# A change to a kernel

A Trainium2 kernel in raw Bass. Each change is traced through the code before it is run; then its result is given, and at the end why.

## The inputs

The reference program's inputs, by name, type and shape:

~~~text
dense_ctx: float32 [512, 16]
ids: int32 [512, 32]
tbl_0: float32 [125000, 32]
tbl_1: float32 [125000, 32]
tbl_2: float32 [1250, 32]
tbl_3: float32 [125000, 32]
tbl_4: float32 [1250, 32]
tbl_5: float32 [1250, 32]
tbl_6: float32 [1000, 32]
tbl_7: float32 [1250, 32]
tbl_8: float32 [1000, 32]
tbl_9: float32 [12500, 32]
tbl_10: float32 [1250, 32]
tbl_11: float32 [125000, 32]
tbl_12: float32 [1000, 32]
tbl_13: float32 [125000, 32]
tbl_14: float32 [125000, 32]
tbl_15: float32 [125000, 32]
tbl_16: float32 [1000, 32]
tbl_17: float32 [1000, 32]
tbl_18: float32 [12500, 32]
tbl_19: float32 [1000, 32]
tbl_20: float32 [1250, 32]
tbl_21: float32 [1000, 32]
tbl_22: float32 [1000, 32]
tbl_23: float32 [1000, 32]
tbl_24: float32 [1000, 32]
tbl_25: float32 [1000, 32]
tbl_26: float32 [1250, 32]
tbl_27: float32 [12500, 32]
tbl_28: float32 [1250, 32]
tbl_29: float32 [1000, 32]
tbl_30: float32 [1000, 32]
tbl_31: float32 [1250, 32]
W_top1: float32 [272, 512]
b_top1: float32 [512]
W_top2: float32 [512, 256]
b_top2: float32 [256]
W_top3: float32 [256, 1]
L0_rec_W0: float32 [1024, 128]
L0_rec_W1: float32 [4096, 128]
~~~

## The kernel

This version passes the check below. Lines that stand in the diff are not repeated here, as marked.

~~~python
from contextlib import ExitStack
import concourse.bass as bass
from concourse import mybir
FP32 = mybir.dt.float32
INT32 = mybir.dt.int32
ALU = mybir.AluOpType
ACT = mybir.ActivationFunctionType
P = 128
B, F, D = 512, 32, 32
J = 128
CTX = 16
N1, N2 = 512, 256
T = B // P
# ... lines 14 to 29 stand in the diff
    with ExitStack() as ctx:
        def sbuf(name, shape, dt=FP32):
            return ctx.enter_context(nc.sbuf_tensor(name, shape, dt))
        def sem(name):
# ... lines 34 to 61 stand in the diff
        top2 = sbuf("top2", [P, M1, N2])
        top3 = sbuf("top3", [P, M2])
        bias1 = sbuf("bias1", [P, M1])
# ... lines 65 to 84 stand in the diff
        blocks_cleared = sem("blocks_cleared")
# ... lines 86 to 108 stand in the diff
        wide_packed = sem("wide_packed")
        x_summed = sem("x_summed")
        x_saved = sem("x_saved")
        h1_summed = sem("h1_summed")
        h1_ready = sem("h1_ready")
        h2_summed = sem("h2_summed")
        h2_ready = sem("h2_ready")
        y_summed = sem("y_summed")
# ... lines 117 to 136 stand in the diff
                    (top1[:, :, :], w_top1[0:2 * J, :].rearrange("(k p) n -> p k n", p=P)),
                    (top1_ctx[:, :], w_top1[2 * J:2 * J + CTX, :]),
                    (top2[:, :, :], w_top2.rearrange("(k p) n -> p k n", p=P)),
                    (top3[:, :], w_top3.rearrange("(k p) n -> p (k n)", p=P)),
                    (bias1[:, :], b_top1.rearrange("(k p) -> p k", p=P)),
                    (bias2[:, :], b_top2.rearrange("(k p) -> p k", p=P)),
                ):
                    sp.dma_start(dst, src).then_inc(tower_loaded, 16)
            with sp.Fori(0, T) as t:
                sp.wait_ge(quad_saved_act, t * NQ + NQ)
# ... lines 147 to 153 stand in the diff
            sp.wait_ge(y_stored, 16)
        @block.gpsimd
        def _(pool):
            nc.gpsimd.memset(ident[:, :], 0.0).then_inc(ident_cleared, 1)
            pool.wait_ge(ident_cleared, 1)
            nc.gpsimd.affine_select(out=ident[:, :], in_=ident[:, :], compare_op=ALU.not_equal, fill=1.0,
                                    base=0, pattern=[[-1, P]], channel_multiplier=1).then_inc(ident_ready, 1)
            pool.wait_ge(ids_loaded, 16)
            for t in range(T):
                if t:
                    pool.wait_ge(rows_turned, t)
                for f in range(F):
                    pool.indirect_dma_start(rows[:, f * D:(f + 1) * D], None, tables[f],
                                            bass.IndirectOffsetOnAxis(idx[:, t, f:f + 1], 0)
                                            ).then_inc(gathered, 16)
# ... lines 169 to 297 stand in the diff
                for i in range(m):
# ... lines 299 to 309 stand in the diff
            def save_x(t):
                act.wait_ge(x_summed, t + 1)
                nc.scalar.copy(inter[:, :, :], ps_x).then_inc(x_saved, 1)
            act.wait_ge(tower_loaded, 16 * 7)
            form_squares(0)
            for k in range(NQ):
                save_quad(0, k)
            with act.Fori(1, T) as t:
                form_squares(t)
# ... lines 319 to 327 stand in the diff
            def mm(*args, **kw):
# ... lines 329 to 410 stand in the diff
                        mm(ps_h1[:, m, :], top1[:, 0, cols], inter[:, 0, :], start=True, stop=False)
                        mm(ps_h1[:, m, :], top1[:, 1, cols], inter[:, 1, :], start=False, stop=False)
# ... lines 413 to 440 stand in the diff
    import concourse.bacc as bacc
    from concourse.bass_utils import run_bass_kernel_spmd
    nc = bacc.Bacc("TRN2", target_bir_lowering=False, num_devices=1)
    arrays = {}
    def dram(name):
        a = np.ascontiguousarray(inputs[name])
        arrays["in_" + name] = a
        return nc.dram_tensor("in_" + name, a.shape, mybir.dt.from_np(a.dtype), kind="ExternalInput").ap()
    tables = [dram(f"tbl_{f}") for f in range(F)]
    args = {name: dram(name) for name in ("dense_ctx", "ids", "W_top1", "b_top1", "W_top2", "b_top2", "W_top3",
                                          "L0_rec_W0", "L0_rec_W1")}
    out = nc.dram_tensor("out", (B, 1), FP32, kind="ExternalOutput").ap()
    build(nc, args["dense_ctx"], args["ids"], tables, args["W_top1"], args["b_top1"], args["W_top2"],
          args["b_top2"], args["W_top3"], args["L0_rec_W0"], args["L0_rec_W1"], out)
    result = run_bass_kernel_spmd(nc, [arrays], core_ids=[0])
    return result.results[0]["out"]
~~~

## The check

Each version is built for the chip and then run in the instruction-level simulator with its race detector on. The run must end, and the outputs must be finite and agree with the reference within bounds. A version can fail by a data race, a semaphore race, a deadlock, NaN or inf, wrong values, a read of memory that it has not written, or a refusal by the build. The simulator fills memory that was never written with NaN and refuses most reads of bytes that still belong to an earlier tile.

## Change 1, to the kernel above

~~~diff
--- before.py
+++ after.py
@@ -14,16 +14,18 @@
 Q = P // D
 G = P // Q
 HALF = F // 2
-S = HALF // 2
-PAIRS = HALF * (HALF - 1) // 2
-ROW = S * HALF
-WRAP = HALF + S
+F4 = F // 4
+NEXT = F4 // 2
+WRAP = F4 + NEXT
+NEAR = 4 * F4 * (F4 - 1) // 2
+SQ = F4 * F4
+FAR = 2 * SQ
+PAIRS = NEAR + FAR
 CROSS = HALF * HALF
-FW = CROSS + F
+LW = SQ + CROSS + F
 BANK = 512
 QUAD = BANK // P
 NQ = G // QUAD
-F8 = F // Q
 HPB = BANK // J
 M1, M2 = N1 // P, N2 // P
 def build(nc, dense_ctx, ids, tables, w_top1, b_top1, w_top2, b_top2, w_top3, w0, w1, out):
@@ -34,28 +36,33 @@
             return ctx.enter_context(nc.semaphore(name))
         idx = sbuf("idx", [P, T, F], INT32)
         rows = sbuf("rows", [P, F * D])
-        fields = sbuf("fields", [P, 2, WRAP, G])
+        fields = sbuf("fields", [P, 4, WRAP, G])
         diag_blocks = sbuf("diag_blocks", [P, G, Q, F])
-        pairs = sbuf("pairs", [P, G, 2, ROW])
+        pairs = sbuf("pairs", [P, G, PAIRS])
         squares = sbuf("squares", [P, G * 2 * F])
         squares_v = squares[:, :].rearrange("p (g k f) -> p g k f", g=G, k=2)
-        sums = sbuf("sums", [P, 2 * F * P + 2 * F8 * P + F * P])
-        at = 2 * F * P
-        tri = sums[:, 0:at].rearrange("p (c h x) -> p c h x", c=2, h=F)
-        packed = sums[:, at:at + 2 * F8 * P].rearrange("p (k f x) -> p k f x", k=2, f=F8)
-        at += 2 * F8 * P
+        sums = sbuf("sums", [P, (F + HALF + 2 * F4 + F) * P])
+        at = F * P
+        near = sums[0:NEAR, 0:at].rearrange("p (h x) -> p h x", h=F)
+        far = sums[:, at:at + HALF * P].rearrange("p (h x) -> p h x", h=HALF)
+        at += HALF * P
+        packed = sums[:, at:at + 2 * F4 * P].rearrange("p (k f x) -> p k f x", k=2, f=F4)
+        at += 2 * F4 * P
         wide = sums[0:2 * F, at:at + F * P].rearrange("p (h x) -> p h x", h=F)
-        moved = sums[:, at:at + F * P].rearrange("p (c h r) -> p c h r", c=2, h=HALF)
-        left = sums[:, 0:F * FW].rearrange("p (h w) -> p h w", h=F)
-        sq_cols = sums[:, F * FW:F * FW + F8 * P].rearrange("p (f r) -> p f r", f=F8)
         w1_sb = sbuf("w1_sb", [P, F, J])
-        w0_sb = sbuf("w0_sb", [P, F8, J])
+        w0_sb = sbuf("w0_sb", [P, F4, J])
         w0_t = squares[:, 0:F * F].rearrange("p (a c) -> p a c", a=F)
-        w0_wrap = squares[:, F * F:F * F + F * WRAP].rearrange("p (k a c) -> p k a c", k=2, a=HALF)
-        w_pair = sbuf("w_pair", [P, 2, ROW])
-        w_cross = sbuf("w_cross", [P, FW])
-        v_pair = sbuf("v_pair", [P, 2, F, J])
-        v_square = sbuf("v_square", [P, F8, J])
+        w0_wrap = squares[:, F * F:F * F + F * WRAP].rearrange("p (u a c) -> p u a c", u=4, a=F4)
+        w_near = sbuf("w_near", [P, NEAR])
+        w_rest = sbuf("w_rest", [P, FAR + CROSS + F])
+        v_near = sbuf("v_near", [P, F, J])
+        v_far = sbuf("v_far", [P, HALF, J])
+        v_square = sbuf("v_square", [P, F4, J])
+        moved_near = sbuf("moved_near", [P, F, NEAR])
+        late = sbuf("late", [P, F4 * P])
+        moved_far = [part.rearrange("p (h r) -> p h r", h=F4)
+                     for part in (sums[:, F * LW:F * LW + F4 * P], late[:, :])]
+        moved_square = squares[:, 0:F4 * P].rearrange("p (f r) -> p f r", f=F4)
         ident = sbuf("ident", [P, P])
         top1 = sbuf("top1", [P, 2, N1])
         top1_ctx = sbuf("top1_ctx", [CTX, N1])
@@ -65,20 +72,39 @@
         bias2 = sbuf("bias2", [P, M2])
         dense = sbuf("dense", [P, T, CTX])
         dense_t = sbuf("dense_t", [CTX, T, P])
-        inter = sbuf("inter", [P, 2, P])
-        hid1 = sbuf("hid1", [P, M1, P])
-        hid2 = sbuf("hid2", [P, M2, P])
+        inter = late[:, 0:2 * P].rearrange("p (k x) -> p k x", k=2)
+        hid1 = late[:, 2 * P:(2 + M1) * P].rearrange("p (m x) -> p m x", m=M1)
+        hid2 = late[:, (2 + M1) * P:(2 + M1 + M2) * P].rearrange("p (m x) -> p m x", m=M2)
         y_row = sbuf("y_row", [1, B])
         psum = ctx.enter_context(nc.psum_tensor("psum", [P, 8, BANK], FP32))
         quad_banks = [[psum[:, 2 * kind + n, :].rearrange("p (x h) -> p h x", h=F) for n in range(2)]
                       for kind in range(3)]
         ps_x = psum[:, 6, 0:2 * P].rearrange("p (k x) -> p k x", k=2)
-        ps_h2 = psum[:, 6, 2 * P:4 * P].rearrange("p (m x) -> p m x", m=M2)
         ps_h1 = psum[:, 7, :].rearrange("p (m x) -> p m x", m=M1)
-        ps_y = psum[0:1, 7, 0:P]
+        ps_h2 = psum[:, 7, 0:M2 * P].rearrange("p (m x) -> p m x", m=M2)
+        ps_y = psum[0:1, 7, M2 * P:(M2 + 1) * P]
+        def view(flat, start, *dims):
+            return bass.AP(flat.tensor, flat.offset + start, [flat.ap[0], *dims])
+        def left_at(h, a, c):
+            a, c = min(a, c), max(a, c)
+            second = h >= HALF
+            if a < HALF <= c:
+                at = SQ + a * HALF + c - HALF
+            elif c < HALF:
+                at = a * F4 + c - F4
+            else:
+                at = SQ + CROSS + F + (a - HALF) * F4 + c - HALF - F4
+            return h * LW + at - second * SQ
+        def squares_at(h):
+            return h * LW + SQ + CROSS - (h >= HALF) * SQ
+        def others(quarter):
+            half = quarter // 2
+            return ((4 * half + 1 - quarter) * F4, F4), ((1 - half) * HALF, HALF)
+        def near_row(s, quarter, i):
+            return (s - 1) * F + quarter * (F4 if s < NEXT else F4 // 2) + i
         ids_loaded = sem("ids_loaded")
         w0_loaded = sem("w0_loaded")
-        w1_loaded = sem("w1_loaded")
+        w1_loaded = [sem(f"w1_loaded{n}") for n in range(4)]
         tower_loaded = sem("tower_loaded")
         ident_cleared = sem("ident_cleared")
         ident_ready = sem("ident_ready")
@@ -86,23 +112,28 @@
         gathered = sem("gathered")
         rows_turned = sem("rows_turned")
         fields_ready = sem("fields_ready")
-        blocks_ready = sem("blocks_ready")
-        pairs_ready = sem("pairs_ready")
+        products_ready = sem("products_ready")
         squares_ready = sem("squares_ready")
         w0_turned = sem("w0_turned")
         w0_t_saved = sem("w0_t_saved")
         dense_turned = sem("dense_turned")
         dense_saved = sem("dense_saved")
+        w_rest_ready = sem("w_rest_ready")
         w0_wrapped = sem("w0_wrapped")
-        w_cross_ready = sem("w_cross_ready")
-        w_pair_ready = sem("w_pair_ready")
+        w_near_ready = sem("w_near_ready")
+        near_cleared = sem("near_cleared")
         left_formed = sem("left_formed")
         left_saved = sem("left_saved")
-        moved_ready = sem("moved_ready")
+        moved_far_ready = sem("moved_far_ready")
+        moved_near_ready = sem("moved_near_ready")
         squares_copied = sem("squares_copied")
-        sq_cols_ready = sem("sq_cols_ready")
+        moved_square_ready = sem("moved_square_ready")
         v_formed = sem("v_formed")
         v_saved = sem("v_saved")
+        v_turned = sem("v_turned")
+        v_added = sem("v_added")
+        v_square_turned = sem("v_square_turned")
+        v_square_saved = sem("v_square_saved")
         quad_formed = sem("quad_formed")
         quad_saved_act = sem("quad_saved_act")
         quad_saved_dve = sem("quad_saved_dve")
@@ -117,20 +148,18 @@
         y_saved = sem("y_saved")
         y_stored = sem("y_stored")
         block = ctx.enter_context(nc.Block())
-        NV = 2 * F // HPB + 2
+        NF, NN = HALF // HPB, F // HPB
         PACKS = 16 * 2 * Q
-        def v_order(k):
-            n = HALF // HPB
-            step, k = divmod(k, 2 * n)
-            half, k = divmod(k, n)
-            return half, ((half + step) % 2) * HALF + k * HPB
+        w0_v = w0.rearrange("(r f c) j -> r c f j", r=Q, f=F4)
         @block.sync
         def _(sp):
             sp.dma_start(idx[:, :, :], ids.rearrange("(t p) f -> p t f", p=P)).then_inc(ids_loaded, 16)
-            w0_v = w0.rearrange("(r f c) j -> r c f j", r=Q, f=F8)
-            for r in range(Q):
+            for r in (0, 1):
                 sp.dma_start(w0_sb[r * F:(r + 1) * F, :, :], w0_v[r]).then_inc(w0_loaded, 16)
-            sp.dma_start(w1_sb[:, :, :], w1.rearrange("(h m) j -> m h j", m=J)).then_inc(w1_loaded, 16)
+            w1_v = w1.rearrange("(h m) j -> m h j", m=J)
+            for n in range(4):
+                part = slice(n * F4, (n + 1) * F4)
+                sp.dma_start(w1_sb[:, part, :], w1_v[:, part, :]).then_inc(w1_loaded[n], 16)
             with nc.allow_non_contiguous_dma(reason="a few hundred biases"):
                 for dst, src in (
                     (dense[:, :, :], dense_ctx.rearrange("(t p) c -> p t c", p=P)),
@@ -147,7 +176,7 @@
                 for kind in range(2):
                     for r in range(Q):
                         sp.dma_start(packed[r * F:(r + 1) * F, kind, :, :],
-                                     wide[kind * F:(kind + 1) * F, r * F8:(r + 1) * F8, :]
+                                     wide[kind * F:(kind + 1) * F, r * F4:(r + 1) * F4, :]
                                      ).then_inc(wide_packed, 16)
             sp.wait_ge(y_saved, T)
             sp.dma_start(out.rearrange("b o -> o b"), y_row[:, :]).then_inc(y_stored, 16)
@@ -169,129 +198,169 @@
         @block.vector
         def _(dve):
             nc.vector.memset(diag_blocks[:, :, :, :], 0.0).then_inc(blocks_cleared, 1)
+            nc.vector.memset(moved_near[:, :, :], 0.0).then_inc(near_cleared, 1)
             dve.wait_ge(w0_t_saved, 1)
             swapped = w0_t.rearrange("p a c -> p c a")
-            nc.vector.tensor_tensor(
-                w_cross[:, 0:CROSS].rearrange("p (a c) -> p a c", a=HALF),
-                w0_t[:, 0:HALF, HALF:F], swapped[:, 0:HALF, HALF:F], ALU.add)
-            nc.vector.tensor_copy(w_cross[:, CROSS:FW], squares[:, 0:F * F:F + 1]).then_inc(w_cross_ready, 1)
-            for half in range(2):
-                own = slice(half * HALF, (half + 1) * HALF)
-                first = slice(half * HALF, half * HALF + S)
-                nc.vector.tensor_tensor(w0_wrap[:, half, :, 0:HALF], w0_t[:, own, own], swapped[:, own, own],
-                                        ALU.add)
-                last = nc.vector.tensor_tensor(w0_wrap[:, half, :, HALF:WRAP], w0_t[:, own, first],
-                                               swapped[:, own, first], ALU.add)
+            for at, first, second in ((0, (0, F4), (F4, HALF)), (SQ, (0, HALF), (HALF, F)),
+                                      (SQ + CROSS + F, (HALF, HALF + F4), (HALF + F4, F))):
+                a, c = slice(*first), slice(*second)
+                n = (a.stop - a.start) * (c.stop - c.start)
+                nc.vector.tensor_tensor(w_rest[:, at:at + n].rearrange("p (a c) -> p a c", a=a.stop - a.start),
+                                        w0_t[:, a, c], swapped[:, a, c], ALU.add)
+            nc.vector.tensor_copy(w_rest[:, SQ + CROSS:SQ + CROSS + F], squares[:, 0:F * F:F + 1]
+                                  ).then_inc(w_rest_ready, 1)
+            quarter_step = (F4 * (F + 1), 4)
+            for at, n in ((0, F4), (F4, NEXT)):
+                last = nc.vector.tensor_tensor(
+                    w0_wrap[:, :, :, at:at + n], view(squares[:, :], 0, quarter_step, (F, F4), (1, n)),
+                    view(squares[:, :], 0, quarter_step, (1, F4), (F, n)), ALU.add)
             last.then_inc(w0_wrapped, 1)
             dve.wait_ge(w0_wrapped, 1)
+            for s in range(1, NEXT + 1):
+                n = F4 if s < NEXT else F4 // 2
+                start = near_row(s, 0, 0)
+                last = nc.vector.tensor_copy(
+                    w_near[:, start:start + 4 * n].rearrange("p (u i) -> p u i", u=4),
+                    view(squares[:, :], F * F + s, (F4 * WRAP, 4), (WRAP + 1, n)))
+            last.then_inc(w_near_ready, 1)
+            left = sums[:, 0:F * LW]
+            def left_view(h, a, c, steps):
+                here = left_at(h, a, c)
+                return view(left, here, *((left_at(h + x, a + y, c + z) - here, n) for (x, y, z), n in steps))
+            dve.wait_ge(near_cleared, 1)
             for half in range(2):
-                for s in range(1, S + 1):
-                    start = F * F + half * HALF * WRAP + s
-                    last = nc.vector.tensor_copy(w_pair[:, half, (s - 1) * HALF:s * HALF],
-                                                 squares[:, start:start + (HALF - 1) * (WRAP + 1) + 1:WRAP + 1])
-            last.then_inc(w_pair_ready, 1)
-            dve.wait_ge(left_saved, F // 2)
-            for half in range(2):
-                other, third = (HALF, 1) if half == 0 else (1, HALF)
-                base = half * HALF * FW
-                def products(i, k, n):
-                    start = base + i * FW + k * other
-                    step = FW + other
-                    v = sums[:, start:start + n * step].rearrange("p (i w) -> p w i", w=step)
-                    return v[:, 0:(HALF - 1) * third + 1:third, :]
-                for s in range(1, S + 1):
-                    for i, j, n in ((0, s, HALF - s), (HALF - s, 0, s)):
-                        last = nc.vector.tensor_tensor(
-                            moved[:, half, :, (s - 1) * HALF + i:(s - 1) * HALF + i + n],
-                            products(i, j, n), products(j, i, n), ALU.add)
-            last.then_inc(moved_ready, 1)
+                dve.wait_ge(left_saved, (half + 1) * F // 4)
+                i, j, c = half * HALF, half * HALF + F4, (1 - half) * HALF
+                for n in range(2):
+                    dst = moved_far[n][:, :, half * SQ:(half + 1) * SQ].rearrange("p h (i j) -> p h i j", i=F4)
+                    last = nc.vector.tensor_tensor(
+                        dst,
+                        left_view(i, j, c + n * F4, (((0, 0, 1), F4), ((1, 0, 0), F4), ((0, 1, 0), F4))),
+                        left_view(j, i, c + n * F4, (((0, 0, 1), F4), ((0, 1, 0), F4), ((1, 0, 0), F4))), ALU.add)
+                last.then_inc(moved_far_ready, 1)
+                for quarter in (2 * half, 2 * half + 1):
+                    for s in range(1, NEXT + 1):
+                        runs = ((0, s, F4 - s), (F4 - s, 0, s)) if s < NEXT else ((0, s, s),)
+                        for i, j, n in runs:
+                            row = near_row(s, quarter, i)
+                            i, j = i + quarter * F4, j + quarter * F4
+                            for c, nc_ in others(quarter):
+                                last = nc.vector.tensor_tensor(
+                                    moved_near[:, c:c + nc_, row:row + n],
+                                    left_view(i, j, c, (((0, 0, 1), nc_), ((1, 1, 0), n) if n > 1 else ((0, 0, 0), 1))),
+                                    left_view(j, i, c, (((0, 0, 1), nc_), ((1, 1, 0), n) if n > 1 else ((0, 0, 0), 1))),
+                                    ALU.add)
+                last.then_inc(moved_near_ready, 1)
             for r in range(Q):
-                last = nc.vector.tensor_copy(
-                    sq_cols[:, :, r * F:(r + 1) * F], left[:, r * F8:(r + 1) * F8, CROSS:FW])
+                last = nc.vector.tensor_copy(moved_square[:, :, r * F:(r + 1) * F],
+                                             view(left, squares_at(r * F4), (LW, F4), (1, F)))
             last.then_inc(squares_copied, 1)
             dve.wait_ge(squares_copied, 1)
             for r in range(Q):
-                half = 1 - r * F8 // HALF
-                other, third = (HALF, 1) if half == 0 else (1, HALF)
-                h0 = r * F8 % HALF
-                start = half * HALF * FW + h0 * third
-                v = sums[:, start:start + HALF * (FW + other)].rearrange("p (i w) -> p w i", w=FW + other)
-                cols = sq_cols[:, :, r * F + half * HALF:r * F + (half + 1) * HALF]
-                last = nc.vector.tensor_tensor(cols, cols, v[:, 0:(F8 - 1) * third + 1:third, :], ALU.add)
-            last.then_inc(sq_cols_ready, 1)
+                for i, n in others(r):
+                    cols = moved_square[:, :, r * F + i:r * F + i + n]
+                    last = nc.vector.tensor_tensor(
+                        cols, cols, left_view(i, i, r * F4, (((0, 0, 1), F4), ((1, 1, 0), n))), ALU.add)
+            last.then_inc(moved_square_ready, 1)
+            def add_moved(k):
+                dve.wait_ge(v_saved, k + 1)
+                dve.wait_ge(v_turned, k + 1)
+                if k < NF:
+                    v, turned = v_far[:, k * HPB:(k + 1) * HPB, :], psum[:, NF + k, :]
+                else:
+                    n = k - NF
+                    v, turned = v_near[0:NEAR, n * HPB:(n + 1) * HPB, :], psum[0:NEAR, 6 + n % 2, :]
+                v = v.rearrange("p h j -> p (h j)")
+                nc.vector.tensor_tensor(v, v, turned, ALU.add).then_inc(v_added, 1)
             def prepare(t):
                 dve.wait_ge(gathered, (t + 1) * (16 * F))
-                for half in range(2):
-                    last = nc.vector.transpose(
-                        fields[:, half, 0:HALF, :].rearrange("p f g -> p (f g)"),
-                        rows[:, half * HALF * D:(half + 1) * HALF * D])
+                for u in range(4):
+                    last = nc.vector.transpose(fields[:, u, 0:F4, :].rearrange("p f g -> p (f g)"),
+                                               rows[:, u * F4 * D:(u + 1) * F4 * D])
                 last.then_inc(rows_turned, 1)
                 dve.wait_ge(rows_turned, t + 1)
-                nc.vector.tensor_copy(fields[:, :, HALF:WRAP, :], fields[:, :, 0:S, :]).then_inc(fields_ready, 1)
-                for q in range(Q):
-                    own = slice(q * D, (q + 1) * D)
-                    last = nc.vector.tensor_copy(
-                        diag_blocks[own, :, q, :].rearrange("p g (k f) -> p g k f", k=2),
-                        fields[own, :, 0:HALF, :].rearrange("p k f g -> p g k f"))
-                last.then_inc(blocks_ready, 1)
+                nc.vector.tensor_copy(fields[:, :, F4:WRAP, :], fields[:, :, 0:NEXT, :]).then_inc(fields_ready, 1)
                 dve.wait_ge(fields_ready, t + 1)
                 for part in range(2):
                     gs = slice(part * G // 2, (part + 1) * G // 2)
+                    for q in range(Q):
+                        own = slice(q * D, (q + 1) * D)
+                        nc.vector.tensor_copy(
+                            diag_blocks[own, gs, q, :].rearrange("p g (u f) -> p g u f", u=4),
+                            fields[own, :, 0:F4, gs].rearrange("p u f g -> p g u f"))
+                    by_group = fields[:, :, :, gs].rearrange("p u f g -> p g u f")
+                    for s in range(1, NEXT + 1):
+                        n = F4 if s < NEXT else F4 // 2
+                        start = near_row(s, 0, 0)
+                        nc.vector.tensor_tensor(
+                            pairs[:, gs, start:start + 4 * n].rearrange("p g (u i) -> p g u i", u=4),
+                            by_group[:, :, :, 0:n], by_group[:, :, :, s:s + n], ALU.mult)
                     for half in range(2):
-                        flat = fields[:, half, :, :].rearrange("p f g -> p (f g)")
-                        for s in range(1, S + 1):
-                            last = nc.vector.tensor_tensor(
-                                pairs[:, gs, half, (s - 1) * HALF:s * HALF],
-                                fields[:, half, 0:HALF, gs].rearrange("p f g -> p g f"),
-                                fields[:, half, s:s + HALF, gs].rearrange("p f g -> p g f"), ALU.mult)
-                    last.then_inc(pairs_ready, 1)
+                        start = NEAR + half * SQ
+                        shape = [P, G // 2, F4, F4]
+                        last = nc.vector.tensor_tensor(
+                            pairs[:, gs, start:start + SQ].rearrange("p g (i j) -> p g i j", i=F4),
+                            by_group[:, :, 2 * half, 0:F4].unsqueeze(3).to_broadcast(shape),
+                            by_group[:, :, 2 * half + 1, 0:F4].unsqueeze(2).to_broadcast(shape), ALU.mult)
+                    last.then_inc(products_ready, 1)
+            def save_quad(t, k):
+                dve.wait_ge(quad_formed, t * NQ + k + 1)
+                for half in range(2):
+                    own = slice(half * SQ, (half + 1) * SQ)
+                    last = nc.vector.tensor_copy(
+                        far[own, :, k * QUAD * Q:(k + 1) * QUAD * Q],
+                        quad_banks[1][k % 2][own, (1 - half) * HALF:(2 - half) * HALF, :])
+                last.then_inc(quad_saved_dve, 1)
+            for k in range(NF):
+                add_moved(k)
             dve.wait_ge(blocks_cleared, 1)
             prepare(0)
-            def save_quads(t):
-                for k in range(NQ):
-                    dve.wait_ge(quad_formed, t * NQ + k + 1)
-                    nc.vector.tensor_copy(tri[0:PAIRS, 1, :, k * QUAD * Q:(k + 1) * QUAD * Q],
-                                          quad_banks[1][k % 2][0:PAIRS]).then_inc(quad_saved_dve, 1)
-            save_quads(0)
+            for n in range(2):
+                add_moved(NF + n)
+            for k in range(NQ):
+                save_quad(0, k)
+                if k < NN - 2:
+                    add_moved(NF + 2 + k)
             with dve.Fori(1, T) as t:
                 prepare(t)
                 dve.wait_ge(x_summed, t)
-                save_quads(t)
+                for k in range(NQ):
+                    save_quad(t, k)
         @block.scalar
         def _(act):
+            for r in (2, 3):
+                act.dma_start(w0_sb[r * F:(r + 1) * F, :, :], w0_v[r]).then_inc(w0_loaded, 16)
             act.wait_ge(w0_turned, 1)
-            nc.scalar.copy(w0_t.rearrange("p (r f) c -> p f r c", f=F8),
+            nc.scalar.copy(w0_t.rearrange("p (r f) c -> p f r c", f=F4),
                            psum[:, 0:2, :].rearrange("p b (f r c) -> p (b f) r c", f=HPB, r=Q)
                            ).then_inc(w0_t_saved, 1)
-            act.wait_ge(dense_turned, 1)
-            nc.scalar.copy(dense_t[:, :, :].rearrange("p t (g q) -> p t q g", q=Q),
-                           psum[0:CTX, 2, :].rearrange("p (t q g) -> p t q g", t=T, q=Q)
-                           ).then_inc(dense_saved, 1)
             for k in range(F // 2):
                 act.wait_ge(left_formed, k + 1)
                 b = 2 + 2 * (k % 3)
-                nc.scalar.copy(left[:, 2 * k:2 * k + 2, :], psum[:, b:b + 2, 0:FW]).then_inc(left_saved, 1)
-            for k in range(NV):
+                nc.scalar.copy(sums[:, 2 * k * LW:2 * (k + 1) * LW].rearrange("p (h w) -> p h w", h=2),
+                               psum[:, b:b + 2, 0:LW]).then_inc(left_saved, 1)
+            for k in range(NF + NN):
                 act.wait_ge(v_formed, k + 1)
-                source = psum[:, k % 8, :]
-                if k < NV - 2:
-                    half, h = v_order(k)
-                    nc.scalar.copy(v_pair[0:PAIRS, half, h:h + HPB, :].rearrange("p h j -> p (h j)"),
-                                   source[0:PAIRS]).then_inc(v_saved, 1)
-                else:
-                    n = k - (NV - 2)
-                    nc.scalar.copy(v_square[:, n * HPB:(n + 1) * HPB, :].rearrange("p h j -> p (h j)"),
-                                   source).then_inc(v_saved, 1)
+                v = v_far[:, k * HPB:(k + 1) * HPB, :] if k < NF else \
+                    v_near[0:NEAR, (k - NF) * HPB:(k - NF + 1) * HPB, :]
+                nc.scalar.copy(v.rearrange("p h j -> p (h j)"), psum[0:v.shape[0], k % 4, :]).then_inc(v_saved, 1)
+            act.wait_ge(v_square_turned, 1)
+            nc.scalar.copy(v_square[:, :, :].rearrange("p h j -> p (h j)"),
+                           psum[:, 4:6, :].rearrange("p b n -> p (b n)")).then_inc(v_square_saved, 1)
+            act.wait_ge(dense_turned, 1)
+            nc.scalar.copy(dense_t[:, :, :].rearrange("p t (g q) -> p t q g", q=Q),
+                           psum[0:CTX, 0, :].rearrange("p (t q g) -> p t q g", t=T, q=Q)
+                           ).then_inc(dense_saved, 1)
             def form_squares(t):
                 act.wait_ge(fields_ready, t + 1)
-                source = fields[:, :, 0:HALF, :].rearrange("p k f g -> p g k f")
+                source = fields[:, :, 0:F4, :].rearrange("p u f g -> p g u f")
                 for kind, fn in ((0, ACT.Square), (1, ACT.Copy)):
-                    nc.scalar.activation(squares_v[:, :, kind, :].rearrange("p g (k f) -> p g k f", k=2),
+                    nc.scalar.activation(squares_v[:, :, kind, :].rearrange("p g (u f) -> p g u f", u=4),
                                          source, fn).then_inc(squares_ready, 1)
             def save_quad(t, k):
                 act.wait_ge(quad_formed, t * NQ + k + 1)
                 columns = slice(k * QUAD * Q, (k + 1) * QUAD * Q)
-                nc.scalar.copy(tri[0:PAIRS, 0, :, columns], quad_banks[0][k % 2][0:PAIRS])
+                nc.scalar.copy(near[:, :, columns], quad_banks[0][k % 2][0:NEAR])
                 nc.scalar.copy(wide[:, :, columns], quad_banks[2][k % 2][0:2 * F]).then_inc(quad_saved_act, 1)
             def hidden(summed, dst, src, bias, done, t, m):
                 act.wait_ge(summed, t + 1)
@@ -299,11 +368,11 @@
                     last = nc.scalar.activation(dst[:, i, :], src[:, i, :], ACT.Relu, bias=bias[:, i:i + 1])
                 last.then_inc(done, 1)
             def tower_step(k, t):
+                if k == 0:
+                    hidden(h1_summed, hid1, ps_h1, bias1, h1_ready, t, M1)
                 if k == 1:
-                    hidden(h1_summed, hid1, ps_h1, bias1, h1_ready, t, M1)
-                if k == 3:
                     hidden(h2_summed, hid2, ps_h2, bias2, h2_ready, t, M2)
-                if k == 5:
+                if k == 2:
                     act.wait_ge(y_summed, t + 1)
                     nc.scalar.copy(y_row[:, bass.ds(t * P, P)].rearrange("p (q g) -> p g q", q=Q),
                                    ps_y.rearrange("p (g q) -> p g q", q=Q)).then_inc(y_saved, 1)
@@ -319,9 +388,12 @@
                 save_x(t - 1)
                 for k in range(NQ):
                     save_quad(t, k)
-                    tower_step(k, t - 1)
+                    if k == 5:
+                        tower_step(0, t - 1)
+                tower_step(1, t - 1)
+                tower_step(2, t - 1)
             save_x(T - 1)
-            for k in range(NQ):
+            for k in range(3):
                 tower_step(k, T - 1)
         @block.tensor
         def _(pe):
@@ -329,82 +401,93 @@
                 return nc.tensor.matmul(*args, **kw)
             pe.wait_ge(ident_ready, 1)
             pe.wait_ge(w0_loaded, 16 * Q)
-            for f in range(F8):
+            for f in range(F4):
                 last = nc.tensor.transpose(psum[:, f // HPB, f % HPB * P:(f % HPB + 1) * P],
                                            w0_sb[:, f, :], ident[:, :])
             last.then_inc(w0_turned, 1)
-            pe.wait_ge(tower_loaded, 16 * 7)
-            for t in range(T):
-                last = nc.tensor.transpose(psum[0:CTX, 2, t * P:(t + 1) * P], dense[:, t, :], ident[:, :])
-            last.then_inc(dense_turned, 1)
-            pe.wait_ge(w1_loaded, 16)
-            pe.wait_ge(w_cross_ready, 1)
-            pe.wait_ge(dense_saved, 1)
+            pe.wait_ge(w_rest_ready, 1)
             for k in range(F // 2):
+                if 2 * k % F4 == 0:
+                    pe.wait_ge(w1_loaded[2 * k // F4], 16)
                 if k >= 3:
                     pe.wait_ge(left_saved, k - 2)
+                start = 0 if 2 * k < HALF else SQ
                 for n in range(2):
-                    last = mm(psum[:, 2 + 2 * (k % 3) + n, 0:FW], w1_sb[:, 2 * k + n, :], w_cross[:, :],
-                              start=True, stop=True)
+                    last = mm(psum[:, 2 + 2 * (k % 3) + n, 0:LW], w1_sb[:, 2 * k + n, :],
+                              w_rest[:, start:start + LW], start=True, stop=True)
                 last.then_inc(left_formed, 1)
-            pe.wait_ge(w_pair_ready, 1)
-            pe.wait_ge(w0_t_saved, 1)
-            for k in range(NV - 2):
-                half, h = v_order(k)
-                own = h // HALF == half
-                if k == 0:
-                    pe.wait_ge(left_saved, F // 2)
-                if not own:
-                    pe.wait_ge(moved_ready, 1)
-                if k >= 8:
-                    pe.wait_ge(v_saved, k - 7)
-                last = mm(psum[0:PAIRS, k % 8, :], w_pair[:, half, 0:PAIRS], w1_sb[:, h:h + HPB, :],
-                          start=True, stop=own)
-                if not own:
-                    for n in range(HPB):
-                        last = mm(psum[0:PAIRS, k % 8, n * J:(n + 1) * J],
-                                  moved[:, half, h % HALF + n, 0:PAIRS], ident[:, :],
-                                  start=False, stop=n == HPB - 1)
+            pe.wait_ge(left_saved, F // 2)
+            for k in range(NF):
+                for half in range(2):
+                    at, h = half * (SQ + CROSS + F), (1 - half) * HALF + k * HPB
+                    last = mm(psum[half * SQ:(half + 1) * SQ, k, :], w_rest[:, at:at + SQ],
+                              w1_sb[:, h:h + HPB, :], start=True, stop=True)
                 last.then_inc(v_formed, 1)
-            pe.wait_ge(sq_cols_ready, 1)
-            for k in range(NV - 2, NV):
-                pe.wait_ge(v_saved, k - 7)
+            pe.wait_ge(moved_far_ready, 2)
+            for h in range(HALF):
+                last = nc.tensor.transpose(psum[:, NF + h // HPB, h % HPB * J:(h % HPB + 1) * J],
+                                           moved_far[h // F4][:, h % F4, :], ident[:, :])
+                if h % HPB == HPB - 1:
+                    last.then_inc(v_turned, 1)
+            pe.wait_ge(w_near_ready, 1)
+            for k in range(NN):
+                pe.wait_ge(v_saved, NF + k - 3)
+                mm(psum[0:NEAR, k % 4, :], w_near[:, :], w1_sb[:, k * HPB:(k + 1) * HPB, :],
+                   start=True, stop=True).then_inc(v_formed, 1)
+            pe.wait_ge(v_added, NF)
+            pe.wait_ge(moved_square_ready, 1)
+            for f in range(F4):
+                last = nc.tensor.transpose(psum[:, 4 + f // HPB, f % HPB * J:(f % HPB + 1) * J],
+                                           moved_square[:, f, :], ident[:, :])
+            last.then_inc(v_square_turned, 1)
+            def turn_near(k):
+                if k >= 2:
+                    pe.wait_ge(v_added, NF + k - 1)
                 for n in range(HPB):
-                    last = nc.tensor.transpose(psum[:, k % 8, n * J:(n + 1) * J],
-                                               sq_cols[:, (k - NV + 2) * HPB + n, :], ident[:, :])
-                last.then_inc(v_formed, 1)
+                    last = nc.tensor.transpose(psum[0:NEAR, 6 + k % 2, n * J:(n + 1) * J],
+                                               moved_near[:, k * HPB + n, :], ident[:, :])
+                last.then_inc(v_turned, 1)
+            pe.wait_ge(moved_near_ready, 2)
+            for k in range(2):
+                turn_near(k)
+            pe.wait_ge(tower_loaded, 16 * 7)
+            pe.wait_ge(v_saved, NF + NN)
+            for t in range(T):
+                last = nc.tensor.transpose(psum[0:CTX, 0, t * P:(t + 1) * P], dense[:, t, :], ident[:, :])
+            last.then_inc(dense_turned, 1)
             def form_quad(t, k, first=False):
                 if k == 0:
-                    pe.wait_ge(blocks_ready, t + 1)
                     pe.wait_ge(squares_ready, 2 * (t + 1))
                 if k % (NQ // 2) == 0:
-                    pe.wait_ge(pairs_ready, 2 * t + 1 + k // (NQ // 2))
+                    pe.wait_ge(products_ready, 2 * t + 1 + k // (NQ // 2))
                 if not first:
                     pe.wait_ge(quad_saved_act, t * NQ + k - 1)
                     pe.wait_ge(quad_saved_dve, t * NQ + k - 1)
                 for n in range(QUAD):
                     g = k * QUAD + n
                     blocks = diag_blocks[:, g, :, :].rearrange("p q h -> p (q h)")
-                    for kind, lhs in enumerate((pairs[:, g, 0, 0:PAIRS], pairs[:, g, 1, 0:PAIRS],
+                    for kind, lhs in enumerate((pairs[:, g, 0:NEAR], pairs[:, g, NEAR:PAIRS],
                                                 squares[:, g * 2 * F:(g + 1) * 2 * F])):
                         last = mm(psum[0:lhs.shape[1], 2 * kind + k % 2, n * P:(n + 1) * P], lhs, blocks,
                                   start=True, stop=True)
                 last.then_inc(quad_formed, 1)
-            def contract(t):
+            def contract(t, behind=None):
                 pe.wait_ge(quad_saved_act, (t + 1) * NQ)
                 pe.wait_ge(quad_saved_dve, (t + 1) * NQ)
-                for half in range(2):
-                    for h in range(F):
-                        mm(ps_x[:, 1, :], v_pair[0:PAIRS, half, h, :], tri[0:PAIRS, half, h, :],
-                           start=half == 0 and h == 0, stop=False)
+                for h in range(F):
+                    mm(ps_x[:, 1, :], v_near[0:NEAR, h, :], near[:, h, :], start=h == 0, stop=False)
+                if behind is not None:
+                    behind()
+                for h in range(HALF):
+                    mm(ps_x[:, 1, :], v_far[:, h, :], far[:, h, :], start=False, stop=False)
                 pe.wait_ge(wide_packed, (t + 1) * PACKS)
-                for f in range(F8):
-                    mm(ps_x[:, 1, :], v_square[:, f, :], packed[:, 0, f, :], start=False, stop=f == F8 - 1)
-                for f in range(F8):
-                    last = mm(ps_x[:, 0, :], w0_sb[:, f, :], packed[:, 1, f, :], start=f == 0, stop=f == F8 - 1)
+                for f in range(F4):
+                    mm(ps_x[:, 1, :], v_square[:, f, :], packed[:, 0, f, :], start=False, stop=f == F4 - 1)
+                for f in range(F4):
+                    last = mm(ps_x[:, 0, :], w0_sb[:, f, :], packed[:, 1, f, :], start=f == 0, stop=f == F4 - 1)
                 last.then_inc(x_summed, 1)
             def tower_step(k, t):
-                if k == 1:
+                if k == 0:
                     pe.wait_ge(x_saved, t + 1)
                     for m in range(M1):
                         cols = slice(m * P, (m + 1) * P)
@@ -413,28 +496,35 @@
                         last = mm(ps_h1[:, m, :], top1_ctx[:, cols], dense_t[:, bass.ds(t, 1), :],
                                   start=False, stop=True)
                     last.then_inc(h1_summed, 1)
-                if k == 3:
+                if k == 1:
                     pe.wait_ge(h1_ready, t + 1)
                     for m in range(M2):
                         for i in range(M1):
                             last = mm(ps_h2[:, m, :], top2[:, i, m * P:(m + 1) * P], hid1[:, i, :],
                                       start=i == 0, stop=i == M1 - 1)
                     last.then_inc(h2_summed, 1)
-                if k == 5:
+                if k == 2:
                     pe.wait_ge(h2_ready, t + 1)
                     for i in range(M2):
                         last = mm(ps_y, top3[:, i:i + 1], hid2[:, i, :], start=i == 0, stop=i == M2 - 1)
                     last.then_inc(y_summed, 1)
-            pe.wait_ge(v_saved, NV)
             for k in range(NQ):
+                if k == 0:
+                    pe.wait_ge(v_square_saved, 1)
+                    pe.wait_ge(dense_saved, 1)
                 form_quad(0, k, first=k < 2)
+                if k < NN - 2:
+                    turn_near(2 + k)
+            pe.wait_ge(v_added, NF + NN)
             contract(0)
             with pe.Fori(1, T) as t:
                 for k in range(NQ):
                     form_quad(t, k)
-                    tower_step(k, t - 1)
-                contract(t)
-            for k in range(NQ):
+                    if k == 4:
+                        tower_step(0, t - 1)
+                tower_step(1, t - 1)
+                contract(t, lambda: tower_step(2, t - 1))
+            for k in range(3):
                 tower_step(k, T - 1)
 def kernel(**inputs):
     import numpy as np
~~~

### Trace

1. The diff, in order.
- Constants: F4=8, NEXT=4, WRAP=12, NEAR=112, SQ=64, FAR=128, PAIRS=240, CROSS=256, LW=352.
- SBUF: `fields`, `pairs` and `sums` are re-laid. `moved_near`, `late`, `v_near`, `v_far`, `w_near` and `w_rest` are new. `moved_square` lies over `squares`; `inter`, `hid1` and `hid2` lie over `late`.
- PSUM: `ps_h2` goes to bank 7, and `ps_y` to other columns of bank 7. Helpers `view`, `left_at` and `others` are new.
- Semaphores: `w1_loaded` becomes four; `blocks_ready` and `pairs_ready` become `products_ready`; `v_turned`, `v_added`, `v_square_turned`, `v_square_saved` and the `moved_*` ones are new.
- Sync and scalar: the `w0_sb` loads are shared by two queues, and `w1_sb` loads in four parts.
- Vector: new weight moves, `add_moved`, `prepare` and `save_quad`.
- Scalar and tensor: new setup order; the tower runs in three steps.

2. Space, in bytes per partition. idx 512, rows 4096, fields 6144, diag_blocks 16384, pairs 30720, squares 8192, sums 49152, w1_sb 16384, w0_sb 4096, w_near 448, w_rest 1664, v_near 16384, v_far 8192, v_square 4096, moved_near 14336, late 4096, ident 512, top and bias tensors 10272, dense 256, dense_t 2048, y_row 2048. The total is 200032. The Trainium skill's SBUF page gives about 208 KiB usable, 212992, so it fits. In `sums`, F*LW = 11264 and `moved_far[0]` ends at 12288, exactly the size.

3. Do the products cover each triple once? A same-quarter pair is near and takes every third field. A cross-quarter pair inside a half is far and takes thirds from the other half only. If a far pair's third is in its own half, it shares a quarter with one member, so `moved_near` or the square columns take it. A cross-half pair always has h beside one member, so it moves to near, far or square. `w_near` rows are (s-1)*32+8u+i, and for s=4 they are 96+4u+i, ending at 111. `pairs` uses the same `near_row`. Within each half, far rows are 8i+j in `w_rest`, `pairs` and `moved_far` alike.

4. Are the strides of `left_view` linear? Far, half 0: `left_at(0,8,16)`=64+128=192, with steps 1 for c, 352 for h and 16 for a. Half 1: `left_at(16,24,0)` is 16*352+8, with steps 16, 352 and 1. Near, quarter 1 with c in quarter 0: min and max swap, giving c step 8 and diagonal step 353. The run s=1, i=7 has n=1, and the `(0,0,0)` branch avoids stepping outside the quarter. Second-half rows subtract SQ, matching the matmul's `start = ... SQ`, whose end 64+352=416 equals the width of `w_rest`. Square columns use `left_view(i, i, r*F4, ...)`: (8,8,0) gives steps 8 and 353. All agree with the layout.

5. Can the overlays be overwritten early? `moved_square` replaces `w0_t`, last read by earlier vector instructions before `w0_wrapped`. The in-place additions follow `dve.wait_ge(squares_copied, 1)` and use disjoint columns. `form_squares(0)` comes after the scalar wait for `v_square_turned`, for which PE had passed both `w_near_ready` and `moved_square_ready`. `near`, `far` and `wide` replace `left` only after `quad_formed`; PE got there through `moved_near_ready` 2 and `moved_square_ready`. PE's own transposes of `moved_far` precede that increment, and the TensorE page states that matmuls complete in program order. `inter` waits for `x_summed`, later still.

6. First reads. `moved_near` is cleared and `near_cleared` is waited for, so own-quarter entries are zero. `left` half 0 needs h 0..15, eight copies, and `(half + 1) * F // 4` is 8. Half 1 waits for 16. The wrap needs columns up to 7+4=11, below 12. Pair products wait for `fields_ready`; the diagonal copies wait for `rows_turned` and `blocks_cleared`. Their readers wait for `products_ready`, incremented by a later vector instruction; the PSUM page calls the vector queue strict FIFO and says engine updates fire on completion.

7. Setup PSUM. Transposed w0 uses banks 0-1 and left uses 2-7. `left_saved` 16 frees all of them before v_far writes banks 0-3. The two M=64 outputs start at partitions 0 and 64, different quadrants, so neither start clears the other's. `moved_far` turns into banks 4-7. v_near k uses bank k%4 and waits for `NF + k - 3`: k=0 waits 1, k=4 waits 5, k=7 waits 8, each the bank's previous copy. `v_added` 4 frees banks 4-7 for the squares (4-5) and near turns (6-7). `turn_near(2)` waits for 5, the near 0 addition; `turn_near(7)` waits for 10, near 5, bank 7's previous user. Dense goes to bank 0 after `v_saved` 12.

8. Is there a cycle at setup? Vector additions 4 and 5 need `v_turned` 5 and 6, which PE gives before any quad. Then vector does save 0, add near 2, save 1, add near 3; PE does quad 0, turn 2, quad 1, turn 3, quad 2. Quad 2 needs one save, already reachable. `turn_near(4)` needs `v_added` 7, near 2, which needs turn 2 and save 0. At the last trip, near 7 follows turn 7 and save 5. Scalar's `form_squares(0)` waits for `prepare(0)`, which waits only for far additions and the gather. It ends.

9. Main loop, t=1. Scalar saves x(0), then quads 0..5, then waits for `h1_summed` 1, given by PE after quad 4. PE's quad 7 needs 8+6=14 scalar saves, reached by saving quad 5 before that wait. `h2_summed` needs `h1_ready`; `behind` needs `h2_ready`, which scalar gives after saves 6 and 7. Vector passes `x_summed` 1 from `contract(0)`. The middle trip t=2 repeats this with values one tile on. After t=3, the final three tower steps find their partners in order.

10. Banks 6 and 7. `ps_h2` overwrites `ps_h1` after `h1_ready`; `ps_y` starts after `h2_ready`, so clearing bank bits hurts no open sum. The next h1 waits for `x_saved` t+1, and scalar's y copy precedes that save in its queue. ps_x half 1 finishes before half 0 starts, so its start flag clears nothing pending. The y group in bank 7 between near and far does not touch bank 6. `contract(t)` follows `tower_step(0, t - 1)`, which waited for the x copy.

11. SBUF reuse across tiles. `near` and `wide` are written after `save_x(t - 1)`, and `far` after `x_summed` t. `pairs`, `diag_blocks` and `squares` are rewritten only after that engine has waited for the last `quad_formed`. `inter` is read by PE before `contract(t)`, and rewritten after `x_summed` t+1. `hid1` and `hid2` rewrites follow later PE sums.

12. Legality and semaphores. No operand exceeds three free dimensions. `add_moved` takes one PSUM input; far reads start at partitions 0 or 64; outputs are fp32 and within a bank for every matmul. `w0_loaded` is awaited only at its full 64 although two queues feed it; each `w1_loaded` has one DMA and a wait of 16. `tower_loaded` counts seven DMAs for 112.

13. Weighing. No fault was found. The riskiest new access is vector's read of `left` through hand-built patterns, with `left` later overlaid by `near`; `pe.wait_ge(moved_square_ready, 1)` ahead of the quads closes the ordering, and the step 4 strides close the values. What remains is a builder objection to the hand-built `bass.AP`. The forecast is a pass.

Verdict before the run: it passes the check (chance of passing: 87 in 100).

### Result

The version passed the check.

## Why change 1 passed

A near version deadlocked:

~~~text
DeadlockException: Deadlock detected!
simulate(): machine quiescent with 19 timeline(s) still parked — deadlock:
  core 0 I-1061: parked on SemWait { wait: SyncWait { sync_type: semaphore, id: 113, ant_name: Some("blocks_ready"), wait_mode: sem_ge_imm, wait_value: Some(1), wait_reg: None }, receive_overhead_ns: 12 }
  core 0 I-292: parked on SemWait { wait: SyncWait { sync_type: semaphore, id: 111, ant_name: Some("rows_turned"), wait_mode: sem_ge_imm, wait_value: Some(2), wait_reg: None }, receive_overhead_ns: 8 }
[cut]
~~~

From that version to this one:

~~~diff
--- before.py
+++ after.py
@@ -113,6 +113,5 @@
         rows_turned = sem("rows_turned")
         fields_ready = sem("fields_ready")
-        blocks_ready = sem("blocks_ready")
-        pairs_ready = sem("pairs_ready")
+        products_ready = sem("products_ready")
         squares_ready = sem("squares_ready")
         w0_turned = sem("w0_turned")
@@ -304,5 +303,5 @@
                             by_group[:, :, 2 * half, 0:F4].unsqueeze(3).to_broadcast(shape),
                             by_group[:, :, 2 * half + 1, 0:F4].unsqueeze(2).to_broadcast(shape), ALU.mult)
-                    last.then_inc(pairs_ready, 1)
+                    last.then_inc(products_ready, 1)
             def save_quad(t, k):
                 dve.wait_ge(quad_formed, t * NQ + k + 1)
@@ -459,8 +458,7 @@
             def form_quad(t, k, first=False):
                 if k == 0:
-                    pe.wait_ge(blocks_ready, t + 1)
                     pe.wait_ge(squares_ready, 2 * (t + 1))
                 if k % (NQ // 2) == 0:
-                    pe.wait_ge(pairs_ready, 2 * t + 1 + k // (NQ // 2))
+                    pe.wait_ge(products_ready, 2 * t + 1 + k // (NQ // 2))
                 if not first:
                     pe.wait_ge(quad_saved_act, t * NQ + k - 1)
~~~

The easiest place to break was the signal that tells TensorE the diagonal blocks are written. The change moves those copies into the `part` loop of `prepare`, and their old `last.then_inc(blocks_ready, 1)` goes. The blocks now need another signal. `last.then_inc(products_ready, 1)` provides it: it sits on the last far product of each part, behind the copies of the same groups `gs` on the same vector queue. The Trainium skill's PSUM page calls that queue strict FIFO and says engine-attached updates fire on completion. `form_quad` waits for 2t+1 at k=0 and 2t+2 at k=4, so quads 0 to 3 read only the first half of the groups and quads 4 to 7 the second.

The near version kept `pe.wait_ge(blocks_ready, t + 1)` with no increment of that semaphore left in the changed code. Its message shows a wait for `blocks_ready` at 1, which is the t=0 wait in `form_quad`. The other line shown, `rows_turned` at 2, fits the pool's gather for t=2: the vector engine had turned tile 0 only, and is likely held in `save_quad(0, 0)` on `quad_formed`, which never came. The rule comes from the code: a semaphore wait needs an increment that can reach its value.

On a chip. No chip run of this version is shown, and a pass in the simulator leaves that open.

The trace in hindsight. The forecast was right. Step 6 decided it: it put the diagonal copies before the later vector instruction that increments `products_ready`. Step 13 ranked another access riskiest, though the near version failed on the signal of step 6.

Step 8 is false in "which waits only for the far additions and the gather": `dve.wait_ge(blocks_cleared, 1)` stands before `prepare(0)`, and inside it stand waits for `rows_turned` and `fields_ready`. All are met by earlier vector instructions, so no cycle follows.

Step 6 is false in "The wrap needs columns up to 7+4=11": at s=4 only four fields per quarter are read, columns 4 to 7, so the highest column read is 7+3=10, at s=3. The wrap copy fills columns 8 to 11, so the conclusion holds.

The pass settles the doubt about a builder objection to the hand-built `bass.AP`, and confirms the space sum of 200032 bytes as fitting.

To carry over. When producer instructions move and the last increment of their semaphore is dropped, find every wait on that semaphore and confirm that it is gone too. Then confirm that the signal that replaces it covers the moved producers, as it does when it is incremented by a compute instruction behind them on the same in-order engine.
